# A change to a kernel

A Trainium2 kernel in raw Bass. Each change is traced through the code before it is run; then its result is given, and at the end why.

## The inputs

From the reference program:

~~~python
kernel_name = 'mk_gnn_resnorm_d2_gnn_r8_830ef0'
~~~

The reference program's inputs, by name, type and shape:

~~~text
x: float32 [6250, 64]
src: int32 [200000]
dst: int32 [200000]
edge_type_5: int32 [200000]
edge_weight: float32 [200000]
edge_weight_n2: float32 [200000]
L0_gnn_W0: float32 [5, 64, 64]
L0_gnn_Al0: float32 [5, 64, 64]
L0_gnn_Ar0: float32 [5, 64, 64]
L0_gnn_W1: float32 [5, 64, 64]
L0_gnn_Al1: float32 [5, 64, 64]
L0_gnn_Ar1: float32 [5, 64, 64]
L0_gnn_Wres: float32 [64, 64]
L0_gnn_bres: float32 [64]
L1_gnn_W: float32 [64, 64]
L1_gnn_b: float32 [64]
L1_gnn_deg_coeff: float32 [2]
L1_gnn_coeff_param: float32 [3]
L1_gnn_scale_param: float32 [1]
~~~

## The kernel

This version passes the check below. Parts that the changes do not touch are left out, as marked.

~~~python
from contextlib import ExitStack, contextmanager
import concourse.bass as bass
from concourse import mybir
F32 = mybir.dt.float32
I32 = mybir.dt.int32
ALU = mybir.AluOpType
ACT = mybir.ActivationFunctionType
AX = mybir.AxisListType
DVE, POOL, SP = mybir.EngineType.DVE, mybir.EngineType.Pool, mybir.EngineType.SP
AE = mybir.EngineType.Activation
P = 128
F = 64
T = 5
# ... lines 14 to 19 left out
NT = -(-NODES // P)
# ... lines 21 to 24 left out
JT = 14
ROWLEN = JT * P
ET = ROWS * JT
# ... lines 28 to 32 left out
STRIP = P
# ... lines 34 to 37 left out
RB = 4
HT = JT // 2
SPG = 4
G0 = 42
R1 = (GROUPS - G0) * SPG
# ... lines 43 to 46 left out
BT = 8
# ... lines 48 to 52 left out
A_IDX, A_W, A_BASE, A_REL, A_LO, A_KEY = range(6)
A_DST, A_SRC = A_REL, A_LO
NA = 6
TINY = 1e-30
def take(eng, sem, n=1):
    eng.wait_ge(sem, n).then_inc(sem, -n)
def build(nc, A, out):
    ctx = ExitStack()
    with ctx:
        scopes = []
        def sem(name, keep=False):
            if keep or not scopes:
# ... lines 65 to 69 left out
        def scope():
# ... lines 71 to 73 left out
            sems = sorted(scopes.pop(), key=lambda s: s.num)
# ... lines 75 to 90 left out
        edge = sb("edge", [P, NA, ET + RB * JT])
# ... lines 92 to 110 left out
        tab_l = [nc.dram_tensor(f"messages{l}", [NPAD * T, F], F32) for l in range(2)]
# ... lines 112 to 126 left out
        with scope() as s1, nc.Block() as block:
# ... lines 128 to 133 left out
            off_f = sb("off_f", [P, 2, JT], F32, s1)
# ... lines 135 to 156 left out
            def _(sp):
# ... lines 158 to 160 left out
                for dst, src in ((raw_s, A["src"]), (raw_d, A["dst"]), (raw_t, A["edge_type_5"]),
                                 (row[:, A_W, :], A["edge_weight"]), (row[:, A_BASE, :], A["edge_weight_n2"])):
# ... lines 163 to 177 left out
            def _(pool):
# ... lines 179 to 181 left out
                pool.memset(edge[:, :, ET:ET + RB * JT], 0.0).then_inc(s_idm, 1)
# ... lines 183 to 192 left out
                pool.iota(iota_p[:, :], [[0, 1]], base=NPAD, channel_multiplier=1,
                          allow_small_or_imprecise_dtypes=True).then_inc(s_id, 1)
                pool.iota(iota_f[:, :], [[1, NT * TWIN]], base=0, channel_multiplier=0,
                          allow_small_or_imprecise_dtypes=True).then_inc(s_id, 1)
            @block.scalar
            def _(act):
# ... lines 199 to 210 left out
                for l in range(2):
                    act.wait_ge(s_wt, l + 1)
                    act.activation(wt[l][:, :, :], ps_w[l][0:F, 0:T * F].rearrange("k (t n) -> k t n", t=T), ACT.Copy).then_inc(s_wtc, 1)
                act.wait_ge(s_csm, 1)
                act.activation(csm[:, 0:3], csm[:, 0:3], ACT.Exp, accum_out=csm[:, 3:4]).then_inc(a, 1)
                act.activation(csm[:, 5:6], csm[:, 4:5], ACT.Exp, scale=-1.0).then_inc(a, 1)
                act.wait_ge(a, 2)
                act.activation(csm[:, 6:7], csm[:, 5:6], ACT.Ln, bias=1.0).then_inc(a, 1)
                def copy(i, q):
                    act.activation(xs[q][:, :].rearrange("p (c f) -> p c f", f=F), x_sb[:, bass.ds(i * CH, CH), :], ACT.Copy).then_inc(s_xs, 1)
                def keep(i, q):
                    take(act, s_xturned)
                    for k, m in ((0, 4), (1, CH - 4)):
                        last = act.activation(feat[:, bass.ds(i * (CH * P) + k * 4 * P, m * P)], ps_turn[q][0:F, k * 512:k * 512 + m * P], ACT.Copy)
                    last.then_inc(s_xkept, 1)
                act.wait_ge(s_x, 32)
                chunks(act, copy, keep)
                act.wait_ge(s_xkept, NCH)
                act.wait_ge(s_z, 1)
                act.activation(lg[0:ROWS, :], lg[0:ROWS, :], ACT.Exp, scale=-1.0).then_inc(a, 1)
# ... lines 231 to 233 left out
                for q in range(2):
                    act.sem_inc(s_turn_free[q], 1)
                with act.Fori(0, JT // 2) as i:
                    for q in range(2):
                        take(act, s_turn_free[q])
                        act.activation(turn[0:ROWS, q, :, :], row[0:ROWS, :, bass.ds(i * (2 * P) + q * P, P)], ACT.Copy).then_inc(s_turn_in[q], 1)
            @block.vector
            def _(dve):
# ... lines 242 to 251 left out
                dve.memset(row[tail_row:ROWS, A_W, :], 0.0).then_inc(s_pad, 1)
# ... lines 253 to 285 left out
                dve.tensor_copy(off_i[R, :].rearrange("p (b k) -> p b k", b=2)[:, :, 0:HT], off_f[R, 0, :].rearrange("p (b k) -> p b k", b=2)).then_inc(s_off, 1)
# ... lines 287 to 289 left out
                link(dve.tensor_tensor(key.rearrange("p (j q) -> p j q", q=P), raw_d[R, :].rearrange("p (j q) -> p j q", q=P),
                                       off_f[R, 1, :].rearrange("p (j o) -> p j o", o=1).to_broadcast([ROWS, JT, P]), ALU.subtract))
# ... lines 292 to 307 left out
                link(dve.tensor_tensor(base, base, row[R, A_W, :], ALU.mult))
# ... lines 309 to 317 left out
                for q in range(2):
                    dve.sem_inc(s_turned_free[q], 1)
                with dve.Fori(0, JT // 2) as i:
                    for q in range(2):
                        take(dve, s_turned[q])
                        dve.sem_inc(s_turn_free[q], 1)
                        for h in range(2):
                            last = dve.tensor_copy(edge.ap().rearrange("p a (r j) -> p a r j", j=JT)[:, 3 * h:3 * h + 3, 0:ROWS, bass.ds(2 * i + q, 1)].rearrange("p a r j -> p a (r j)"),
# ... lines 326 to 328 left out
            def _(pe):
# ... lines 330 to 352 left out
                with pe.Fori(0, JT // 2) as i:
# ... lines 354 to 360 left out
        def table_phase(layer):
# ... lines 362 to 364 left out
            with scope() as s2, nc.Block() as block:
# ... lines 366 to 383 left out
                def _(dve):
                    def inputs(i, q):
                        x = feat[:, bass.ds(i * (CH * P), CH * P)]
# ... lines 387 to 419 left out
                def _(sp):
                    rows = tab_l[layer].ap().rearrange("(i p t) f -> p i (t f)", p=P, t=T)
                    def store(i, q):
                        take(sp, s_msg)
                        sp.sem_inc(s_prod_free, 1)
                        sp.dma_start(rows[:, bass.ds(i * CH, CH), :], msg[q][:, :, :]).then_inc(s_out[q], 16)
                    for q in range(2):
                        sp.sem_inc(s_out[q], 16)
# ... lines 428 to 440 left out
                def _(act):
# ... lines 442 to 445 left out
                    def products(i, q):
                        take(act, s_prod_free)
                        for c in range(CH):
                            take(act, s_h)
                            if layer:
                                act.activation(skip[:, bass.ds(i * CH + c, 1), :].rearrange("p c f -> p (c f)"), ps_h[c][:, T * F + natt:ncol], ACT.Copy)
                            act.activation(prod[q][:, c, :], ps_h[c][:, 0:T * F + natt], ACT.Copy).then_inc(s_prod if c == CH - 1 else s_h_free, 1)
                        take(act, s_lk)
                        act.sem_inc(s_h_free, 1)
                        if layer == 0:
                            act.activation(lk[q][:, :, :], lk[q][:, :, :], ACT.Sigmoid).then_inc(s_att, 1)
                        else:
                            act.activation(lk[q][:, :, :], lk[q][:, :, :], ACT.Exp, scale=-1.0).then_inc(s_att, 1)
                    act.sem_inc(s_h_free, CH)
                    act.sem_inc(s_prod_free, 2)
                    chunks(act, inputs, products)
        def general_edges(n):
            with scope() as s5, nc.Block() as block:
# ... lines 464 to 468 left out
                s_pad, s_rows, s_f, s_z, s_zd = (sem(f"g_{k}{n}") for k in ("pad", "rows", "f", "z", "zd"))
                s_in, s_out, s_back = (sem(f"g_{k}{n}") for k in ("in", "out", "back"))
                @block.vector
                def _(dve):
# ... lines 473 to 478 left out
                    with dve.Fori(0, JT) as i:
                        take(dve, s_out)
                        for k, arr in enumerate((A_SRC, A_DST)):
                            last = dve.tensor_copy(edge.ap().rearrange("p a (r j) -> p a r j", j=JT)[:, arr, 0:ROWS, bass.ds(i, 1)].rearrange("p r j -> p (r j)"),
# ... lines 483 to 485 left out
                def _(act):
                    act.wait_ge(s_f, 1)
                    act.sem_inc(s_back, 1)
                    with act.Fori(0, JT) as i:
                        take(act, s_back)
                        act.activation(turn[0:ROWS, :, :], rowf[0:ROWS, :, bass.ds(i * P, P)], ACT.Copy).then_inc(s_in, 1)
                @block.tensor
                def _(pe):
                    with pe.Fori(0, JT) as i:
# ... lines 495 to 511 left out
        def edge_phase(n, tabs, width, key, tables):
            ng = len(tabs)
            with scope() as s3, nc.Block() as block:
                idx = sb(f"idx{n}", [P, 2, ng, BT], I32, s3)
                keyf = sb(f"keyf{n}", [P, 2, BT], F32, s3)
                rows = sb(f"rows{n}", [P, 2, ng, BT, width], F32, s3)
# ... lines 518 to 526 left out
                s_idx = [sem(f"s_idx{n}{q}") for q in range(2)]
                s_idx_free = [sem(f"s_idx_free{n}{q}") for q in range(2)]
                s_got = [sem(f"s_got{n}{q}", True) for q in range(2)]
                s_rows_free = [sem(f"s_rows_free{n}{q}") for q in range(2)]
                s_key, s_wm, s_sum = sem(f"s_key{n}"), sem(f"s_wm{n}"), sem(f"s_sum{n}")
# ... lines 532 to 537 left out
                def _(pool):
                    def gather(q, first=False):
                        take(pool, s_idx[q])
                        if not first:
                            take(pool, s_rows_free[q])
                        for g in range(ng):
                            for k in range(BT):
                                pool.indirect_dma_start(rows[:, q, g, k, :], None, tabs[g][0].ap(),
                                                        bass.IndirectOffsetOnAxis(ap=idx[:, q, g, k:k + 1], axis=0)).then_inc(s_got[q], 16)
                    def scatter(q, done=None):
                        take(pool, s_out)
                        for k in range(BT):
                            if done is not None:
                                pool.wait_ge(s_add[k], done).then_inc(s_out_free[1 - q], 1)
                            pool.indirect_dma_start(tables[k].ap(), bass.IndirectOffsetOnAxis(ap=sidx[:, q, k:k + 1], axis=0),
# ... lines 553 to 568 left out
                def _(act):
                    for q in range(2):
                        act.sem_inc(s_idx_free[q], 1)
                    with act.Fori(0, NB // 2) as i:
                        for q in range(2):
                            take(act, s_idx_free[q])
                            for g in range(ng):
                                last = act.activation(idx[:, q, g, :], edge[:, tabs[g][1], bass.ds(i * (2 * BT) + q * BT, BT)], ACT.Copy)
                            last.then_inc(s_idx[q], 1)
                            act.activation(keyf[:, q, :], edge[:, key, bass.ds(i * (2 * BT) + q * BT, BT)], ACT.Copy).then_inc(s_keyf, 1)
                @block.tensor
                def _(pe):
                    pe.sem_inc(s_key_free, 1)
                    with pe.Fori(0, NB // 2) as i:
                        for q in range(2):
# ... lines 584 to 589 left out
                            take(pe, s_wm)
# ... lines 591 to 594 left out
                def _(dve):
# ... lines 596 to 598 left out
                    for q in range(2):
                        dve.sem_inc(s_out_free[q], BT)
                    with dve.Fori(0, NB // 2) as i:
                        for q in range(2):
                            at = i * (2 * BT) + q * BT
                            take(dve, s_key)
                            kq = keyf[:, q, :].rearrange("p (k o) -> p k o", o=1).to_broadcast([P, BT, P])
                            link(dve.tensor_tensor(same[:, :, :], ps_key[:, :].rearrange("p (k c) -> p k c", k=BT), kq, ALU.is_equal))
                            dve.sem_inc(s_key_free, 1)
                            low = lower[:, :].rearrange("p (o c) -> p o c", o=1).to_broadcast([P, BT, P])
                            link(dve.tensor_tensor(before[:, :, :], same[:, :, :], low, ALU.mult))
                            link(dve.tensor_reduce(dup[:, 0, :], before[:, :, :], AX.X, ALU.max))
                            spare = iota_p[:, 0:1].to_broadcast([P, BT])
                            link(dve.tensor_tensor(dup[:, 1, :], spare, keyf[:, q, :], ALU.subtract))
                            link(dve.tensor_tensor(dup[:, 2, :], dup[:, 1, :], dup[:, 0, :], ALU.mult))
                            take(dve, s_out_free[q], BT)
                            link(dve.tensor_tensor(sidx[:, q, :], dup[:, 2, :], keyf[:, q, :], ALU.add))
                            dve.wait_ge(s_got[q], i * (16 * BT * ng) + 16 * BT * ng).then_inc(s_idx_free[q], 1)
                            if n < 2:
                                wq = edge[:, A_W, bass.ds(at, BT)].rearrange("p (k o) -> p k o", o=1).to_broadcast([P, BT, F])
                                dve.tensor_tensor(wmsg[:, :, :], rows[:, q, 0, :, :], wq, ALU.mult).then_inc(s_wm, 1)
                            else:
                                link(dve.tensor_tensor(wmsg[:, :, :], rows[:, q, 0, :, 0:F], rows[:, q, 1, :, 0:F], ALU.mult))
                                link(dve.tensor_reduce(sc[:, 0, :], wmsg[:, :, :], AX.X, ALU.add))
                                link(dve.tensor_tensor(sc[:, 1, :], rows[:, q, 0, :, F], rows[:, q, 1, :, F], ALU.mult))
                                link(dve.tensor_scalar(sc[:, 1, :], sc[:, 1, :], EPS_SIM, None, ALU.max))
                                link(dve.reciprocal(sc[:, 2, :], sc[:, 1, :]))
                                link(dve.tensor_tensor(sc[:, 0, :], sc[:, 0, :], sc[:, 2, :], ALU.mult))
                                link(dve.tensor_scalar(sc[:, 3, :], sc[:, 0, :], 0.0, coeff[:, 0:1], ALU.max, ALU.mult))
                                link(dve.tensor_scalar(sc[:, 4, :], sc[:, 0, :], 0.0, coeff[:, 1:2], ALU.min, ALU.mult))
                                link(dve.tensor_tensor(sc[:, 3, :], sc[:, 3, :], sc[:, 4, :], ALU.add))
                                link(dve.tensor_tensor(sc[:, 5, :], sc[:, 3, :], edge[:, A_BASE, bass.ds(at, BT)], ALU.mult))
                                cq = sc[:, 5, :].rearrange("p (k o) -> p k o", o=1).to_broadcast([P, BT, F])
                                dve.tensor_tensor(wmsg[:, :, :], rows[:, q, 1, :, 0:F], cq, ALU.mult).then_inc(s_wm, 1)
                            take(dve, s_sum)
                            dve.sem_inc(s_rows_free[q], 1)
                            dve.tensor_copy(outm[:, q, :, :], ps_sum[:, :].rearrange("p (k f) -> p k f", k=BT)).then_inc(s_out, 1)
        def general_sums(n):
            with scope() as s6, nc.Block() as block:
                buf = [sb(f"gbuf{n}{k}", [P, NT, F], F32, s6) for k in range(2)]
                s_load, s_used, v = [sem(f"s_load{n}{k}") for k in range(2)], sem(f"s_used{n}"), sem(f"v_sums{n}")
                @block.sync
                def _(sp):
                    for k in range(BT):
                        if k >= 2:
                            sp.wait_ge(s_used, k - 1)
                        sp.dma_start(buf[k % 2][:, :, :], sums[n][k].ap()[0:NPAD, :].rearrange("(i p) f -> p i f", p=P)).then_inc(s_load[k % 2], 16)
                @block.vector
                def _(dve):
                    for k in range(BT):
                        dve.wait_ge(s_load[k % 2], 16 * (k // 2 + 1))
                        if k:
                            dve.wait_ge(s_used, k)
                            dve.tensor_tensor(acc[:, :, :], acc[:, :, :], buf[k % 2][:, :, :], ALU.add).then_inc(s_used, 1)
                        else:
                            dve.tensor_copy(acc[:, :, :], buf[0][:, :, :]).then_inc(s_used, 1)
                for other in (block.scalar, block.tensor, block.gpsimd):
                    other(lambda eng: eng.sem_inc(v, 1))
        def general_path(n):
            general_edges(n)
            tabs = [(tab_l[n], A_IDX)] if n < 2 else [(tab_g, A_SRC), (tab_g, A_DST)]
            edge_phase(n, tabs, F if n < 2 else F + 1, A_DST if n < 2 else A_SRC, sums[n])
            general_sums(n)
        def fast_path(l):
            rows_it, sept_it = ((16, 24), (8, 8))[l]
            sept0, slot0 = ((0, 0), (G0 * SPG, G0 + 1))[l]
            tile0 = sept0 * HT
            tiles_it = sept_it * HT
            begin = [u * tiles_it // rows_it for u in range(rows_it + 1)]
            starts = {begin[u]: u for u in range(rows_it)}
            ends = {begin[u + 1] - 1: u for u in range(rows_it)}
            with scope() as s8, nc.Block() as block:
                KB = 4
                AHEAD = KB - 1
                strip = [sb(f"strip{l}{k}", [P, NT, STRIP], F32, s8) for k in range(2)]
                turned = [sb(f"turned{l}{k}", [P, 4 * P], F32, s8) for k in range(2)]
                idx = sb(f"fidx{l}", [P, RB, JT], I32, s8)
                rows = sb(f"frows{l}", [P, RB, JT, F], F32, s8)
                hot = sb(f"hot{l}", [P, 2, JT, WIN], F32, s8)
                hot_lo = sb(f"hot_lo{l}", [P, 2, HT, P], F32, s8)
                hot_key = sb(f"hot_key{l}", [P, KB, NT * TWIN], F32, s8)
                zcol = sb(f"zcol{l}", [P, 1], F32, s8)
                ps_sum = psum(f"fps_sum{l}", [P, 512], s8)
                ps_iota = psum(f"fps_iota{l}", [P, 512], s8)
                ps_b = [psum(f"fps_b{l}{k}", [P, 512], s8) for k in range(KB)]
# ... lines 684 to 695 stand in the diff
                    return (piece[0] // 4 + (1 - k) * len(PIECES)) % 2
                @block.gpsimd
                def _(pool):
                    for q in range(RB):
                        pool.sem_inc(s_rows_free[q], 1)
                    with pool.Fori(0, LOOPS) as i:
                        for u in range(rows_it):
                            q = u % RB
                            take(pool, s_idx[q])
                            take(pool, s_rows_free[q])
                            for k in range(JT):
                                pool.indirect_dma_start(rows[:, q, k, :], None, tab_l[l].ap(),
                                                        bass.IndirectOffsetOnAxis(ap=idx[:, q, k:k + 1], axis=0)).then_inc(s_got[q], 16)
                @block.scalar
# ... lines 710 to 723 stand in the diff
                        indices(u, u)
                    for j in range(2):
                        act.sem_inc(s_stored[j], 16)
                    act.wait_ge(s_zc, 1)
                    zero(strip[0][:, :, :], NT).then_inc(s_zeroed[0], 1)
# ... lines 729 to 742 stand in the diff
                def _(sp):
                    def store(slot, k):
                        for n, piece in enumerate(PIECES):
                            take(sp, s_piece)
                            if n == len(PIECES) - 1:
                                sp.sem_inc(s_zeroed[k], 1)
                            a, b = piece[0], piece[-1] + 1
                            j = side(k, piece)
                            sp.dma_start(adj.ap()[bass.ds(slot, 1), :, a * P:b * P].rearrange("o w n -> (o w) n"), turned[j][:, 0:(b - a) * P]).then_inc(s_stored[j], 16)
                    with sp.Fori(0, LOOPS) as i:
                        for j in range(sept_it // SPG):
                            store(i * (sept_it // SPG) + (j + slot0), 1 - j % 2)
                    store(LOOPS * (sept_it // SPG) + slot0, 1)
                @block.tensor
                def _(pe):
                    def turn(k, piece):
                        if piece[0] == 0:
                            take(pe, s_full[k])
                        take(pe, s_t_free)
                        for n, hi in enumerate(piece):
                            last = pe.transpose(ps_t[side(k, piece)][:, n * P:(n + 1) * P], strip[k][:, hi, :], ident[:, :])
# ... lines 764 to 769 stand in the diff
                    pe.sem_inc(s_t_free, 2)
                    with pe.Fori(0, LOOPS) as i:
                        for s in range(sept_it):
                            todo = list(PER[s % SPG])
                            for k in range(HT):
                                n = s * HT + k
                                take(pe, s_key)
                                pe.matmul(ps_b[n % KB][:, 0:NT * TWIN], hot_lo[:, s % 2, k, :], hot_key[:, n % KB, :], start=True, stop=True).then_inc(s_b, 1)
                                if starts.get(n, 0) > 0:
                                    sum_row(starts[n] - 1)
                                if todo and (k % 2 == 1 or k == HT - 1):
                                    turn(1 - s // SPG % 2, todo.pop(0))
                        sum_row(rows_it - 1)
                    for u in range(4):
                        for piece in PER[u]:
                            turn(1, piece)
                @block.vector
                def _(dve):
                    dve.memset(zcol[:, :], 0.0).then_inc(s_zc, 1)
# ... lines 789 to 794 stand in the diff
                        return edge[:, array, bass.ds(at, n)].rearrange("p (k o) -> p k o", o=1).to_broadcast([P, n, width])
                    def one_hot(out_ap, array, at, n, width):
                        return dve.tensor_tensor(out_ap, ps_iota[:, 0:width].rearrange("p (o c) -> p o c", o=1).to_broadcast([P, n, width]),
                                                 per_edge(array, at, n, width), ALU.is_equal)
                    def key(i, n):
                        at = i * tiles_it + (n + tile0)
                        dve.tensor_scalar(hot_key[:, n % KB, :], iota_f[:, :], edge[:, A_KEY, bass.ds(at, 1)], edge[:, A_BASE, bass.ds(at, 1)],
                                          ALU.is_equal, ALU.mult).then_inc(s_key, 1)
# ... lines 803 to 811 stand in the diff
                    with dve.Fori(0, LOOPS) as i:
                        for s in range(sept_it):
                            _, offv = nc.values_load_multi_w_load_instructions(offs[0:1, bass.ds(i * (sept_it * 8) + (s + sept0) * 8, HT)], engines=[DVE], min_val=0, max_val=STRIP - TWIN, skip_runtime_bounds_check_because="the windows were checked")
                            one_hot(hot_lo[:, (s + 1) % 2, :, :], A_LO, i * tiles_it + ((s + 1) * HT + tile0), HT, P)
                            st = s // SPG % 2
                            if s % SPG == 0:
                                take(dve, s_zeroed[st])
                            for k in range(HT):
                                n = s * HT + k
                                if n in starts:
                                    u = starts[n]
                                    row = i * rows_it + u
                                    _, (windows[u],) = nc.values_load_multi_w_load_instructions(firsts[0:1, bass.ds(2 * row, 1)], engines=[DVE], min_val=0, max_val=NODES - 1, skip_runtime_bounds_check_because="the windows were checked")
                                take(dve, s_b)
                                take(dve, v)
                                part = strip[st][:, :, bass.ds(offv[k], TWIN)]
                                dve.tensor_tensor(part, part, ps_b[n % KB][:, 0:NT * TWIN].rearrange("p (h w) -> p h w", w=TWIN), ALU.add).then_inc(v, 1)
                                key(i, n + AHEAD)
                                if n - 2 in starts:
                                    u = starts[n - 2]
                                    one_hot(hot[:, u % 2, :, :], A_REL, (i * rows_it + u) * JT, JT, WIN)
                                if starts.get(n - 3, 0) > 0:
                                    add_sums(starts[n - 3] - 1)
                                if s % SPG == SPG - 1 and k == HT - 1:
# ... lines 836 to 847 stand in the diff
            OWN = 6
            first_row, n_rows = R1, ROWS - R1
            before = [0] + READY[:-1]
            units, visits, first_of = [], [], []
            for c in range(NCH):
                first_of.append(len(units))
                for b in range(2 * c + 2):
                    ps = range(before[c] if b < 2 * c else 0, READY[c])
                    visits.append((b, len(units), len(units) + len(ps) - 1))
                    units += [(b, p) for p in ps]
            first_of.append(len(units))
            visit_of = {u: k for k, (b, lo, hi) in enumerate(visits) for u in range(lo, hi + 1)}
            again = {}
            for k, (b, lo, hi) in enumerate(visits):
                again[k] = [j for j in range(k) if visits[j][0] == b]
            STEPS = ["back", "ln", "std", "ln2", "xt0", "xk0", "xt1", "xk1", "wh", "skip", "store", "nrm", "unit", "ut0", "uk0", "ut1", "uk1", "win", "load"]
            needs = [max(0, 16 * (c + 1) + 1 - first_row) if c < NCH - 1 else n_rows for c in range(NCH)]
            plan, shared = [], {}
            chain = [(c, step) for c in range(NCH) for step in STEPS]
            done, todo_u = 0, 0
            def some(n, rows_added):
                nonlocal done, todo_u
                for _ in range(n):
                    for _ in range(2):
                        if done < len(chain) and rows_added >= needs[chain[done][0]]:
                            plan.append(("fin",) + chain[done])
                            done += 1
                    if todo_u < first_of[done // len(STEPS)]:
                        plan.append(("unit", todo_u))
                        todo_u += 1
            plan.append(("hot", 0))
            for r in range(n_rows):
                if r + 1 < n_rows:
                    plan.append(("hot", r + 1))
                some(OWN - 1, r)
                plan.append(("sum", r))
                some(1, r)
                plan.append(("add", r))
            alone = todo_u
            while done < len(chain) or todo_u < len(units):
                some(1, n_rows)
            on_pool = [u for u in range(alone, len(units)) if (u - alone) % 2 == 1]
            plan += [("unit", u) for u in range(len(units), len(units) + LAG + 2)]
            count = {}
            by = [0, 0]
            for u in range(len(units)):
                k = int(u in on_pool)
                by[k] += 1
                count[u] = (k, by[k])
            with ExitStack() as s4, scope() as s12, nc.Block() as block:
                unit_t = sb("unit_t", [P, NGPAD], F32, s4)
                wh_g = sb("wh_g", [P, GROUPS, F], F32, s4)
                unit_g = sb("unit_g", [P, PAIRS, STRIP], F32, s4)
                pos = sb("pos", [P, 2, 2, SB], F32, s4)
                idx = sb("lidx", [P, RB, JT], I32, s4)
                rows = sb("lrows", [P, RB, JT, F], F32, s4)
                hot = sb("lhot", [P, 2, JT, WIN], F32, s4)
                t1 = sb("t1", [P, CH, F], F32, s4)
                t2 = sb("t2", [P, CH, F], F32, s4)
                both = sb("both", [P, CH * P], F32, s4)
                nrm = sb("nrm", [P, NT], F32, s4)
                low = sb("low", [P, 2], F32, s4)
                adj_x = sb("adj_x", [P, 2, SB], F32, s4)
                con_x = sb("con_x", [P, 2, SB], F32, s4)
                spare_e = edge.ap()[:, A_LO:A_KEY + 1, :].rearrange("p a e -> p (a e)")
                spare_a = acc.ap().rearrange("p i f -> p (i f)")
                adj_b = [spare_e[:, k * 2 * SB:(k + 1) * 2 * SB].rearrange("p (g n) -> p g n", g=2) for k in range(NA - 1)] + [adj_x[:, :, :]]
                con = [spare_a[:, k * 2 * SB:(k + 1) * 2 * SB].rearrange("p (g n) -> p g n", g=2) for k in range(CB - 1)] + [con_x[:, :, :]]
                stage_u = both[:, :].rearrange("p (c a f) -> p c a f", c=CH, a=2)
                xt = both[0:F, :]
                out_t = sums_t
                ps_sum = psum("l_sum", [P, 512], s4)
                ps_h = psum("l_h", [P, 512], s4)
                ps_c = [psum(f"l_c{k}", [P, 2, 512], s4) for k in range(2)]
                ps_o = [psum(f"l_o{k}", [P, 512], s4) for k in range(2)]
                def ls(name):
                    return sem(f"l_{name}")
                s_idx, s_idx_free, s_rows_free = ([ls(f"{n}{q}") for q in range(RB)] for n in ("idx", "idx_free", "rows_free"))
                s_got = [sem(f"l_got{q}", True) for q in range(RB)]
                s_hot, s_agg, s_add = (ls(n) for n in ("hot", "agg", "add"))
# ... lines 928 to 933 left out
                s_zero, s_wz, s_tab, s_min, s_minT, v = (ls(n) for n in ("zero", "wz", "tab", "min", "minT", "v"))
# ... lines 935 to 947 left out
                def _(pool):
                    for q in range(RB):
                        pool.sem_inc(s_rows_free[q], 1)
                    with pool.Fori(0, n_rows // RB):
                        for q in range(RB):
                            take(pool, s_idx[q])
                            take(pool, s_rows_free[q])
                            for k in range(JT):
                                pool.indirect_dma_start(rows[:, q, k, :], None, tab_l[1].ap(),
                                                        bass.IndirectOffsetOnAxis(ap=idx[:, q, k:k + 1], axis=0)).then_inc(s_got[q], 16)
# ... lines 958 to 960 left out
                def _(sp):
# ... lines 962 to 970 left out
                    for event in plan:
# ... lines 972 to 976 left out
                        elif event[0] == "fin":
# ... lines 978 to 985 left out
                            elif step == "load":
                                sp.wait_ge(s_tab, 16 * (c + 1))
                                for g in groups_of(c):
                                    at = nc.values_load(firsts[0:1, 4 * g + 1:4 * g + 2], engines=[SP], min_val=0, max_val=NODES - 1, skip_runtime_bounds_check_because="dst is below the number of nodes")
                                    sp.dma_start(wh_g[:, g:g + 1, :], wh_rows.ap()[bass.ds(at, STRIP), :].rearrange("p (o f) -> p o f", o=1)).then_inc(s_whg[c], 16)
                    sp.wait_ge(s_whg[NCH - 1], 16 * len(groups_of(NCH - 1)))
                @block.tensor
                def _(pe):
# ... lines 994 to 1017 left out
                    def sum_row(r):
# ... lines 1019 to 1021 left out
                        pe.wait_ge(s_got[r % RB], (r // RB + 1) * JT * 16).then_inc(s_idx_free[r % RB], 1)
                        for k in range(JT):
                            last = pe.matmul(ps_sum[0:F, 0:WIN], rows[:, r % RB, k, :], hot[:, r % 2, k, :], start=(k == 0), stop=(k == JT - 1))
# ... lines 1025 to 1074 left out
                def _(act):
                    def indices(r):
                        act.activation(idx[:, r % RB, :], edge[:, A_IDX, (first_row + r) * JT:(first_row + r + 1) * JT], ACT.Copy).then_inc(s_idx[r % RB], 1)
                    def unit_kept(c, half):
                        lo, n = HALF[half]
                        at = (c * CH + lo) * P
                        act.activation(unit_t[:, at:at + n * P], ps_h[:, 0:n * P], ACT.Copy).then_inc(s_uk, 1)
                    for r in range(RB):
                        indices(r)
                    for event in plan:
                        if event[0] == "unit":
                            u = event[1]
                            if u < len(units):
                                act.wait_ge(s_c, u + 1)
                                act.activation(pos[:, u % 2, :, :], ps_c[u % 2][:, :, 0:SB], ACT.Relu, scale=coeff[:, 4:5]).then_inc(s_pos, 1)
                        elif event[0] == "add":
                            r = event[1]
                            if r + RB < n_rows:
                                take(act, s_idx_free[r % RB])
                                indices(r + RB)
                        elif event[0] == "fin":
# ... lines 1096 to 1099 left out
                            elif step in ("xk0", "xk1"):
# ... lines 1101 to 1103 left out
                                act.activation(xt[:, lo * P:(lo + n) * P], ps_h[0:F, 0:n * P], ACT.Copy).then_inc(s_xk, 1)
# ... lines 1105 to 1113 left out
                            elif step == "win":
                                act.wait_ge(s_uk, 2 * c + 2)
                                for g in groups_of(c):
                                    h, p = g % 2, g // 2
                                    at = nc.values_load(firsts[0:1, 4 * g + 1:4 * g + 2], engines=[AE], min_val=0, max_val=NODES - 1, skip_runtime_bounds_check_because="dst is below the number of nodes")
                                    act.activation(unit_g[h * F:(h + 1) * F, p, :], unit_t[h * F:(h + 1) * F, bass.ds(at, STRIP)], ACT.Copy).then_inc(s_win, 1)
                @block.vector
                def _(dve):
# ... lines 1122 to 1138 left out
                    def weights(r):
                        if r >= 2:
                            dve.wait_ge(s_agg, r - 1)
                        for j in range(JT):
                            at = (first_row + r) * JT + j
                            last = dve.tensor_scalar(hot[:, r % 2, j, :], iota_f[:, 0:WIN], edge[:, A_REL, at:at + 1], edge[:, A_W, at:at + 1], ALU.is_equal, ALU.mult)
                        last.then_inc(s_hot, 1)
                    def add_sums(r):
# ... lines 1147 to 1149 left out
                        dve.sem_inc(s_rows_free[r % RB], 1)
                        if r:
                            dve.wait_ge(s_add, r)
                        part = feat[:, bass.ds(window, WIN)]
# ... lines 1154 to 1222 left out
        def turn_back(name, cols, k, eye, own=False):
            with scope() as s9, nc.Block() as block:
# ... lines 1225 to 1228 left out
                def _(pool):
                    pool.sem_inc(s_sp, 1)
# ... lines 1231 to 1237 left out
                def _(act):
                    def keep(i, q):
                        take(act, s_out)
                        act.activation(acc[:, bass.ds(i * CH, CH), :], ps[q][:, 0:CH * F].rearrange("p (c f) -> p c f", f=F), ACT.Copy).then_inc(s_free, 1)
                    chunks(act, nothing, keep)
                @block.vector
                def _(dve):
                    def copy(i, q):
                        take(dve, s_free)
                        dve.tensor_copy(stage[q][0:k, :], cols[0:k, bass.ds(i * (CH * P), CH * P)]).then_inc(s_in, 1)
                    dve.sem_inc(s_free, 2)
# ... lines 1249 to 1262 left out
        def turn_in():
            with scope() as s15, nc.Block() as block:
# ... lines 1265 to 1268 left out
                def _(pool):
                    pool.sem_inc(s_sp, 1)
# ... lines 1271 to 1274 left out
                def _(act):
                    with act.Fori(0, NT) as i:
                        take(act, s_out)
                        act.activation(feat[:, bass.ds(i * P, P)], ps[:, :], ACT.Copy).then_inc(s_free, 1)
                @block.vector
                def _(dve):
                    dve.sem_inc(s_free, 1)
                    with dve.Fori(0, NT) as i:
                        take(dve, s_free)
                        dve.tensor_copy(ti[:, :], acc[:, bass.ds(i, 1), :].rearrange("p o f -> p (o f)")).then_inc(s_in, 1)
# ... lines 1285 to 1306 left out
        def normalise():
            with scope() as s11, nc.Block() as block:
              v, s_var, s_std = sem("v_n1"), sem("s_var1"), sem("s_std1")
              s_stage, s_turned, s_xt, s_wh, s_sq, s_nrm, s_pad = (sem(f"n_{k}") for k in ("stage", "turned", "xt", "wh", "sq", "nrm", "pad"))
# ... lines 1311 to 1314 left out
              ps_t = psum("ps_t2", [P, 2, 512], s11)
# ... lines 1316 to 1322 left out
              def _(sp):
                  sp.sem_inc(s_other, 1)
              @block.scalar
              def _(act):
                  def turned(i, q):
                      take(act, s_turned)
                      for k, m in ((0, 4), (1, CH - 4)):
                          last = act.activation(xt[q][0:F, k * 4 * P:(k * 4 + m) * P], ps_t[0:F, k, 0:m * P], ACT.Copy)
# ... lines 1331 to 1333 left out
                  chunks(act, turned, nothing)
# ... lines 1335 to 1337 left out
              def _(pe):
                  def turn(i, q):
                      take(pe, s_stage)
                      for c in range(CH):
                          last = pe.matmul(ps_t[0:F, c // 4, c % 4 * P:(c % 4 + 1) * P], stage[q][:, c * F:(c + 1) * F], ident[:, :], start=True, stop=True)
# ... lines 1343 to 1351 left out
              def _(dve):
# ... lines 1353 to 1355 left out
                  def copy(i, q):
                      dve.tensor_copy(stage[q][:, :].rearrange("p (c f) -> p c f", f=F), x_sb[:, bass.ds(i * CH, CH), :]).then_inc(s_stage, 1)
                  def bias(i, q):
                      take(dve, s_wh)
                      dve.tensor_tensor(skip[:, bass.ds(i * CH, CH), :], ps_h[q][:, 0:CH * F].rearrange("p (c f) -> p c f", f=F),
# ... lines 1361 to 1392 left out
        with nc.Else():
            with scope() as s16, nc.Block() as block:
# ... lines 1395 to 1405 left out
                for other in (block.scalar, block.tensor, block.gpsimd):
                    other(lambda eng: eng.sem_inc(s_o, 1))
            general_path(2)
            with scope() as _, nc.Block() as block:
# ... lines 1410 to 1414 left out
                for other in (block.scalar, block.tensor, block.gpsimd, block.sync):
                    other(lambda eng: eng.sem_inc(s_o, 1))
# ... lines 1417 to 1456 left out
~~~

## The check

Each version is built for the chip and then run in the instruction-level simulator with its race detector on. The run must end, and the outputs must be finite and agree with the reference within bounds. A version can fail by a data race, a semaphore race, a deadlock, NaN or inf, wrong values, a read of memory that it has not written, or a refusal by the build. The simulator fills memory that was never written with NaN and refuses most reads of bytes that still belong to an earlier tile.

## Change 1, to the kernel above

~~~diff
--- before.py
+++ after.py
@@ -684,12 +684,12 @@
                 ps_t = [psum(f"fps_t{l}{k}", [P, 512], s8) for k in range(2)]
                 def fs(name):
                     return sem(f"f{l}_{name}")
-                s_idx, s_idx_free, s_rows_free = ([fs(f"{n}{q}") for q in range(RB)] for n in ("idx", "idx_free", "rows_free"))
+                s_idx, s_rows_free = ([fs(f"{n}{q}") for q in range(RB)] for n in ("idx", "rows_free"))
                 s_got = [sem(f"f{l}_got{q}", True) for q in range(RB)]
                 s_wm, s_agg, s_key, s_b = (fs(n) for n in ("wm", "agg", "key", "b"))
                 s_full, s_zeroed, s_stored = ([fs(f"{n}{k}") for k in range(2)] for n in ("full", "zeroed", "stored"))
                 s_t, s_t_free, s_piece = (fs(n) for n in ("t", "t_free", "piece"))
-                v, v_agg, s_zc, s_iota = fs("v"), fs("v_agg"), fs("zc"), fs("iota")
+                v, v_agg, s_zc, s_iota, s_sum_free = fs("v"), fs("v_agg"), fs("zc"), fs("iota"), fs("sum_free")
                 PIECES = [list(range(k, min(k + 4, NT))) for k in range(0, NT, 4)]
                 PER = [PIECES[0:4], PIECES[4:8], PIECES[8:12], PIECES[12:13]]
                 def side(k, piece):
@@ -710,14 +710,13 @@
                 def _(act):
                     def zero(part, n):
                         return act.activation(part, zcol[:, 0:1].rearrange("p (a b) -> p a b", a=1).to_broadcast([P, n, STRIP]), ACT.Copy)
-                    def pieces(k, u):
-                        for piece in PER[u]:
-                            a, b = piece[0], piece[-1] + 1
-                            j = side(k, piece)
-                            take(act, s_t)
-                            take(act, s_stored[j], 16)
-                            act.activation(turned[j][:, 0:(b - a) * P], ps_t[j][:, 0:(b - a) * P], ACT.Copy).then_inc(s_t_free, 1)
-                            zero(strip[k][:, a:b, :], b - a).then_inc(s_piece, 1)
+                    def keep(k, piece):
+                        a, b = piece[0], piece[-1] + 1
+                        j = side(k, piece)
+                        take(act, s_t)
+                        take(act, s_stored[j], 16)
+                        act.activation(turned[j][:, 0:(b - a) * P], ps_t[j][:, 0:(b - a) * P], ACT.Copy).then_inc(s_t_free, 1)
+                        zero(strip[k][:, a:b, :], b - a).then_inc(s_piece, 1)
                     def indices(u, row):
                         act.activation(idx[:, u % RB, :], edge[:, A_IDX, bass.ds(row * JT, JT)], ACT.Copy).then_inc(s_idx[u % RB], 1)
                     for u in range(RB):
@@ -729,14 +728,20 @@
                     zero(strip[1][:, :, :], NT).then_inc(s_full[1], 1)
                     with act.Fori(0, LOOPS) as i:
                         for s in range(sept_it):
-                            pieces(1 - s // SPG % 2, s % SPG)
+                            todo = list(PER[s % SPG])
                             for n in range(s * HT, (s + 1) * HT):
+                                if todo and (n % HT % 2 == 1 or n % HT == HT - 1):
+                                    keep(1 - s // SPG % 2, todo.pop(0))
                                 if n in ends:
                                     u = ends[n]
-                                    take(act, s_idx_free[u % RB])
+                                    act.wait_ge(s_got[u % RB], i * (rows_it // RB * JT * 16) + (u // RB + 1) * JT * 16)
                                     indices(u, i * rows_it + (u + RB))
+                                    for k in range(JT):
+                                        last = act.activation(rows[:, u % RB, k, :], rows[:, u % RB, k, :], ACT.Copy, scale=edge[:, A_W, bass.ds((i * rows_it + u) * JT + k, 1)])
+                                    last.then_inc(s_wm, 1)
                     for u in range(4):
-                        pieces(1, u)
+                        for piece in PER[u]:
+                            keep(1, piece)
                     for j in range(2):
                         take(act, s_stored[j], 16)
                 @block.sync
@@ -764,6 +769,7 @@
                         last.then_inc(s_t, 1)
                     def sum_row(u):
                         take(pe, s_wm)
+                        take(pe, s_sum_free)
                         for k in range(JT):
                             last = pe.matmul(ps_sum[0:F, 0:WIN], rows[:, u % RB, k, :], hot[:, u % 2, k, :], start=(k == 0), stop=(k == JT - 1))
                         last.then_inc(s_agg, 1)
@@ -789,6 +795,8 @@
                     dve.tensor_copy(ps_iota[:, 0:P], iota_f[:, 0:P]).then_inc(s_iota, 1)
                     dve.wait_ge(s_iota, 1)
                     dve.memset(feat[:, :], 0.0).then_inc(v_agg, 1)
+                    take(dve, v_agg)
+                    dve.sem_inc(s_sum_free, 1)
                     dve.sem_inc(v, 1)
                     windows = {}
                     def per_edge(array, at, n, width):
@@ -803,9 +811,10 @@
                     def add_sums(u):
                         take(dve, s_agg)
                         dve.sem_inc(s_rows_free[u % RB], 1)
-                        take(dve, v_agg)
                         part = feat[:, bass.ds(windows[u], WIN)]
                         dve.tensor_tensor(part, part, ps_sum[0:F, 0:WIN], ALU.add).then_inc(v_agg, 1)
+                        take(dve, v_agg)
+                        dve.sem_inc(s_sum_free, 1)
                     one_hot(hot_lo[:, 0, :, :], A_LO, tile0, HT, P)
                     for n in range(AHEAD):
                         key(0, n)
@@ -836,12 +845,7 @@
                                     take(dve, v)
                                     dve.sem_inc(s_full[st], 1)
                                     dve.sem_inc(v, 1)
-                                if n in ends:
-                                    u = ends[n]
-                                    dve.wait_ge(s_got[u % RB], i * (rows_it // RB * JT * 16) + (u // RB + 1) * JT * 16).then_inc(s_idx_free[u % RB], 1)
-                                    dve.tensor_tensor(rows[:, u % RB, :, :], rows[:, u % RB, :, :], per_edge(A_W, (i * rows_it + u) * JT, JT, F), ALU.mult).then_inc(s_wm, 1)
                         add_sums(rows_it - 1)
-                    take(dve, v_agg)
                     take(dve, v)
         def last_rows():
             CB, NA, LAG = 4, 4, 3
~~~

### Trace

1. The diff, in order.
- Semaphores: `s_idx_free` is dropped and `s_sum_free` is added.
- ACT: `pieces` becomes `keep`, called per tile under the condition PE uses for `turn`.
- ACT at `ends`: waits on `s_got`, refills `idx`, scales `rows[:, q, k, :]` in place by `edge[:, A_W, ...]`, increments `s_wm`.
- ACT epilogue: loops `keep(1, piece)`.
- PE: `sum_row` also takes `s_sum_free`, guarding bank `ps_sum`.
- DVE prologue: takes `v_agg`, then increments `s_sum_free` once.
- DVE `add_sums`: the `v_agg` take moves behind the add, followed by `s_sum_free`.
- DVE at `ends`: the `s_got` wait and the multiply go, and so does the final `take(dve, v_agg)`.

2. Numbers. For l=0, `tiles_it` = 24*7 = 168 with 16 rows, so `begin` = 0, 10, 21, 31, ..., 157, 168. For l=1, `tiles_it` = 56 with 8 rows, so `begin` = 0, 7, ..., 49, 56.

3. The removed multiply carried more than the product. Its `s_wm` came from DVE, after `one_hot(hot[:, u % 2, ...])`, so it also told PE that `hot` was ready. ACT never touches `hot`. Does PE now read `hot` too early?
- DVE writes `hot` for row u in slot begin[u]+2, after that slot's key.
- PE calls `sum_row(u)` in tile begin[u+1], after `take(pe, s_key)` for that tile. That key is issued in DVE slot begin[u+1]-3.
- l=0, u=0: `hot` in slot 2, key 10 in slot 7.
- l=1, u=0: `hot` in slot 2, key 7 in slot 4.
- Last row: l=0 writes `hot` in slot 159, and PE has taken key 167, issued in slot 164. l=1 writes in slot 51, and key 55 is from slot 52.
- All `s_key` increments come from DVE in order, one take per tile, so the m-th take needs the m-th key. The VectorE queue is strict FIFO, and the key completes behind the one-hot. Rows u>0 also have `add_sums(u-1)` in slot begin[u]+3, later than the one-hot, feeding `s_sum_free`.
The `hot` read stays ordered, by `s_key`.

4. Overwriting `hot[u % 2]` needs `sum_row(u-2)` finished. `add_sums(u-2)` runs in slot begin[u-1]+3 and takes `s_agg`, before slot begin[u]+2. Across a trip, row 15 (or 7) is closed by `add_sums(rows_it - 1)` after the tile loop, before row 1 of the next trip.

5. `ps_sum`: the old `s_wm` also kept PE from starting row u+1 before DVE had read row u. Now `s_sum_free` starts at 1 and row 0 takes it to 0. DVE takes `s_agg`, adds, waits for `v_agg` from that very add, then increments. Row 1 starts only then. The next trip's row 0 uses the increment from the closing `add_sums`. There is one token throughout, so no PE write overlaps a DVE read of that bank.

6. `v_agg`: the memset increments and the take empties it before the first add. Each add increments and is waited on at once. The add into `feat` therefore follows the previous one, and the last add is already waited on when the final take disappears. `s_sum_free` ends at 1, as `s_t_free` ends at 2. The code that resets them is left out.

7. `rows` and `idx` on ACT.
- In tile begin[u+1]-1, ACT waits for `s_got[u % RB]` to reach (u//4+1)*224 plus i*(rows_it//4)*224. Row 0 gives 224, row 4 gives 448; the next trip of l=0 starts at 896 + 224. Fourteen gathers of 16 are 224, the full count, so all data has landed.
- `indices(u, ... + RB)` then overwrites `idx[q]`, whose reader gathers are complete. That replaces `s_idx_free`.
- Can the next gather write `rows[q]` while ACT scales it? Pool may have `s_idx`, but it also takes `s_rows_free[q]`. DVE increments that after `s_agg`, behind PE's `sum_row(u)`, behind ACT's `s_wm`. So no gather overlaps, nor can its increments enter the earlier `s_got` wait.
- The increment sits on the fourteenth activation only. The Trainium skill page "TensorE: Matmul & The Clock Gate" calls ACT strict FIFO, so the earlier thirteen precede it.

8. Operands: `scale` is a [P, 1] fp32 SBUF slice over all 128 partitions, and input and output are the same [P, F] slice. The Trainium skill's "ScalarE: Activation LUTs" allows scale as a per-partition pointer. The offset is (i*rows_it+u)*JT + k, the column that `per_edge` gave for tile k. Each row vector gets its own weight once; the same product in fp32. Nothing printed suggests the register offset is refused: DVE's `key` uses such scalars. The helper's own checks are not shown.

9. `keep` placement. For HT=7 the condition holds at k=1, 3, 5, 6: four pieces when s%4 is 0, 1 or 2, and one at k=1 when it is 3. PE pops at the same tiles. Both see 13 pieces in order, so `s_t`, `s_t_free`, `side` and `s_stored` match up. The epilogue has the same 13. Strip zeroing still follows `s_t`.

10. Can the engines lock?
- PE tile m needs key m (DVE slot m-3). At m=begin[u+1] it also needs `s_wm` from ACT tile m-1 and `s_sum_free` from slot begin[u]+3, or from the previous trip.
- ACT tile m needs PE turns up to tile m, and gather u, which needs `add_sums(u-4)` in slot begin[u-3]+3, far behind.
- DVE slot m needs `s_b` of tile m. `add_sums(u)` in slot begin[u+1]+3 needs PE tile begin[u+1].
- `s_zeroed` at a group's start needs the last piece, ACT tile 22 of the earlier group. ACT's row waits before that tile rest on earlier DVE slots only. `s_full` is set in the group's last slot, and PE takes it two tiles later.
- Final `sum_row(15)` needs ACT tile 167, whose turns are all at earlier tiles; its `add_sums` follows.
Every dependency points to earlier work, so there is no cycle.

11. Weighing. The riskiest access is PE reading `hot`, which lost the semaphore that covered it; `take(pe, s_key)` for tile begin[u+1] closes it, with two slots to spare in l=1. `ps_sum` is closed by `take(pe, s_sum_free)`. No fault is found; what remains is the unshown handling of a register-offset scale. The forecast is that the version passes.

Verdict before the run: it passes the check (chance of passing: 88 in 100).

### Result

The version passed the check. It also gave the right result on a Trainium2 chip.

## Why change 1 passed

A near version failed with a data race:

~~~text
PsumBankConflict: PSUM bank conflict (core 0): PE WRITE(fps_sum1) and the earlier DVE READ(fps_sum1) both use PSUM bank 0, partitions 0-31, and nothing orders them: the earlier instruction is DVE instruction #3127 and engine PE is only synchronized with DVE instructions through #3126.
Prior Instruction I-14448 : DVE TensorTensor out=[dt.float32@sums_t_set:R[DVE_tmp_14451][[6352, 64], [1, 80]]] in=[dt.float32@sums_t_set:R[DVE_tmp_14451][[6352, 64], [1, 80]], dt.float32@fps_sum1_set:[[512, 64], [1, 80]]] op=AluOpType.add  update:S[f1_v_agg]++1
[cut]
~~~

From that version to this one:

~~~diff
--- before.py
+++ after.py
@@ -690,5 +690,5 @@
                 s_full, s_zeroed, s_stored = ([fs(f"{n}{k}") for k in range(2)] for n in ("full", "zeroed", "stored"))
                 s_t, s_t_free, s_piece = (fs(n) for n in ("t", "t_free", "piece"))
-                v, v_agg, s_zc, s_iota = fs("v"), fs("v_agg"), fs("zc"), fs("iota")
+                v, v_agg, s_zc, s_iota, s_sum_free = fs("v"), fs("v_agg"), fs("zc"), fs("iota"), fs("sum_free")
                 PIECES = [list(range(k, min(k + 4, NT))) for k in range(0, NT, 4)]
                 PER = [PIECES[0:4], PIECES[4:8], PIECES[8:12], PIECES[12:13]]
@@ -770,4 +770,5 @@
                     def sum_row(u):
                         take(pe, s_wm)
+                        take(pe, s_sum_free)
                         for k in range(JT):
                             last = pe.matmul(ps_sum[0:F, 0:WIN], rows[:, u % RB, k, :], hot[:, u % 2, k, :], start=(k == 0), stop=(k == JT - 1))
@@ -795,4 +796,6 @@
                     dve.wait_ge(s_iota, 1)
                     dve.memset(feat[:, :], 0.0).then_inc(v_agg, 1)
+                    take(dve, v_agg)
+                    dve.sem_inc(s_sum_free, 1)
                     dve.sem_inc(v, 1)
                     windows = {}
@@ -809,7 +812,8 @@
                         take(dve, s_agg)
                         dve.sem_inc(s_rows_free[u % RB], 1)
-                        take(dve, v_agg)
                         part = feat[:, bass.ds(windows[u], WIN)]
                         dve.tensor_tensor(part, part, ps_sum[0:F, 0:WIN], ALU.add).then_inc(v_agg, 1)
+                        take(dve, v_agg)
+                        dve.sem_inc(s_sum_free, 1)
                     one_hot(hot_lo[:, 0, :, :], A_LO, tile0, HT, P)
                     for n in range(AHEAD):
@@ -843,5 +847,4 @@
                                     dve.sem_inc(v, 1)
                         add_sums(rows_it - 1)
-                    take(dve, v_agg)
                     take(dve, v)
         def last_rows():
~~~

The easiest place to break was `ps_sum`, a single bank that DVE reads in `add_sums` and PE rewrites in the next `sum_row`. With the weighting moved to ACT, `s_wm` no longer shows that DVE has read the previous row. `take(pe, s_sum_free)` restores that order: DVE increments it only after `take(dve, v_agg)`, which waits on the add itself.

In the near version only keys tied PE to DVE here. For l=1 rows are 7 tiles long. DVE slot 52 issues key 55 and then the add of `add_sums(6)`. PE's `sum_row(7)` follows tile 55, so it has taken key 55 but nothing later. That likely is the reported pair: PE is synchronized "through #3126", and the add reading `fps_sum1` is #3127. Earlier l=1 rows have a key from the slot after the add. In l=0 the last key comes from slot 164 and `add_sums(14)` from slot 160, so those were ordered.

The deciding rule comes from the message and the Trainium skill's PSUM page: a PE write and a DVE read of one bank and quadrant must be ordered. `hot` stays ordered by the keys, even in the last l=1 row: slot 51 against slot 52.

The trace in hindsight. The forecast was right. Step 5 decided it: one `s_sum_free` token, returned only after the add has completed. Step 11 is false in "with two slots to spare in l=1": for the last row `hot` is written in slot 51 and key 55 is issued in slot 52, so one slot, as step 3's own numbers show. Step 5 did not work out that the keys alone miss just one l=1 row. Step 6 left the reset of `s_sum_free` to unprinted code, and step 8 left the helper's handling of a register-offset `scale` open; the build, the simulator run and the correct chip result settle both for this kernel.

To carry over. When a producer step moves from DVE to another engine, list what its old semaphore also ordered, here the reuse of a PSUM bank. Compare any remaining incidental order at the last row after the loop, where the newest key can come just before the read.
